# A change to a kernel

A Trainium2 kernel in raw Bass. Each change is traced through the code before it is run; then its result is given, and at the end why.

## The inputs

From the reference program:

~~~python
kernel_name = 'mk_conv_preact_d2_conv_nchw256_r2_e0f8a0'
~~~

The reference program's inputs, by name, type and shape:

~~~text
x: float32 [4, 128, 32, 32]
L0_conv_w_off: float32 [27, 128, 3, 3]
L0_conv_b_off: float32 [27]
L0_conv_weight: float32 [128, 128, 3, 3]
L0_conv_bias: float32 [128]
L0_conv_gamma: float32 [128]
L0_conv_beta: float32 [128]
L1_conv_w1: float32 [128, 128, 3, 3]
L1_conv_gamma1: float32 [128]
L1_conv_beta1: float32 [128]
L1_conv_w2: float32 [128, 128, 3, 3]
L1_conv_gamma2: float32 [128]
L1_conv_beta2: float32 [128]
~~~

## The kernel

This version passes the check below. Parts that the changes do not touch are left out, as marked.

~~~python
from contextlib import ExitStack
import concourse.bass as bass
from concourse import mybir
F32 = mybir.dt.float32
F32R = mybir.dt.float32r
I32 = mybir.dt.int32
ALU = mybir.AluOpType
ACT = mybir.ActivationFunctionType
AX = mybir.AxisListType
B, C, H, W = 4, 128, 32, 32
P = 128
K = 3
TAPS = K * K
HW = H * W
OFFC = 3 * TAPS
GRP = 32
EPS = 1e-5
BIG = 512
# ... lines 19 to 32 left out
WROWS = 8
WGRPS = H // WROWS
SPECULATED = 3
RING = 2
ROWS = H + 2
PW = W + 2
# ... lines 39 to 41 left out
def build(nc, x, w_off, b_off, wd, bias, gamma, beta, w1, g1, be1, w2, g2, be2, out):
# ... lines 43 to 47 left out
    with ExitStack() as ctx:
        def sb(name, shape, dt=F32, of=None):
            return (of or ctx).enter_context(nc.sbuf_tensor(name, shape, dt))
        def sem(name):
            return ctx.enter_context(nc.semaphore(name))
        GN0, GN8, GN1, BN1, BN2 = range(5)
        xs = sb("xs", [P, B, HW])
        xb = sb("xb", [P, B, HW])
        xhi = sb("xhi", [P, RING * ROWS, PW], F32R)
        xlo = sb("xlo", [P, RING * ROWS, PW], F32R)
# ... lines 58 to 60 left out
        q1 = sb("q1", [P, TAPS, P], F32R)
        with ExitStack() as own:
            wscr = sb("wscr", [P, C * TAPS], F32, own)
        q2 = sb("q2", [P, TAPS, P], F32R)
# ... lines 65 to 70 left out
        zpad = sb("zpad", [K * W, 2 * P])
        ident = sb("ident", [P, P])
        g32 = sb("g32", [P, P])
        g16 = sb("g16", [P, P])
# ... lines 75 to 80 stand in the diff
        coli = sb("coli", [P, K * WC], I32)
        rowi = sb("rowi", [P, WR], I32)
        ctab = sb("ctab", [P, K, WC])
        rtab = sb("rtab", [P, WR])
# ... lines 85 to 89 left out
        st = sb("st", [P, 5, 2 * B, 6])
        mv = sb("mv", [P, 5, B, 2])
        nsm = sb("nsm", [P, 5, 10, B])
# ... lines 93 to 120 left out
        r1 = sb("r1", [P, B, HW])
        PS = ctx.enter_context(nc.psum_tensor("PS", [P, 2 * B, BIG], F32))
# ... lines 123 to 127 left out
        Q_PS = PS[:, 2, P:P + K * P]
        FZ_PS = [PS[:, m, 0:P] for m in range(2)]
        FO_PS = [PS[:, 2 + m, 0:P] for m in range(2)]
        x_in = [sem(f"x_in{b}") for b in range(B)]
        woff_in, wd_in, w1_in, w2_in, vec_in, boff_in = (
            sem(n) for n in ("woff_in", "wd_in", "w1_in", "w2_in", "vec_in", "boff_in"))
        gps, consts, dch, pads, zeroed, tabs, tab_ok = (
            sem(n) for n in ("gps", "consts", "dch", "pads", "zeroed", "tabs", "tab_ok"))
        gn_in, gn_mean, gn_dev, gn_msq, gn_var, gn_std, gn_ok = (
            sem(n) for n in ("gn_in", "gn_mean", "gn_dev", "gn_msq", "gn_var", "gn_std", "gn_ok"))
        xhi_ok, xlo_ok, xn_ok = sem("xhi_ok"), sem("xlo_ok"), sem("xn_ok")
        xt_mm, xthi_ok, xtlo_ok, zpad_out = sem("xt_mm"), sem("xthi_ok"), sem("xtlo_ok"), sem("zpad_out")
        xt_out = [sem(f"xt_out{b}") for b in range(B)]
        patch_in = [sem(f"patch_in{i}") for i in range(PATCHES)]
        woff_t, woff_hi, woff_ok = sem("woff_t"), sem("woff_hi"), sem("woff_ok")
        wd_t, wd_hi, wd_ok = sem("wd_t"), sem("wd_hi"), sem("wd_ok")
        off_mm, off_tail, off_sum, off_t = (sem(n) for n in ("off_mm", "off_tail", "off_sum", "off_t"))
        rep_in = [sem(f"rep_in{b}") for b in range(B)]
        mask_ok, far_in, far_t, far_ok = (sem(n) for n in ("mask_ok", "far_in", "far_t", "far_ok"))
        hat_d, hat_a, hat_ok, rowm_ok, vt_ok = (sem(n) for n in ("hat_d", "hat_a", "hat_ok", "rowm_ok", "vt_ok"))
        s_mm, shi_ok, slo_ok = sem("s_mm"), sem("shi_ok"), sem("slo_ok")
        v_mm, vhi_ok, vlo_ok = sem("v_mm"), sem("vhi_ok"), sem("vlo_ok")
        o_mm, y_ok, y_done = sem("o_mm"), sem("y_ok"), sem("y_done")
        tern_fold, tern_ex, tern_in, tern_tr, tern_rd, tern_bc, tern_th, tern_c, tern_b, tern_ok = (
            sem(n) for n in ("tern_fold", "tern_ex", "tern_in", "tern_tr", "tern_rd", "tern_bc", "tern_th",
                             "tern_c", "tern_b", "tern_ok"))
        q_t, q_ok = sem("q_t"), sem("q_ok")
        f_om, f_pos, f_xn, f_xl, f_xw, f_zmm, f_z, f_v, f_s, f_mm, f_y, f_any = (
            sem(n) for n in ("f_om", "f_pos", "f_xn", "f_xl", "f_xw", "f_zmm", "f_z", "f_v", "f_s", "f_mm", "f_y", "f_any"))
# ... lines 157 to 167 stand in the diff
        IN_LOOP = [(n, b) for b in range(B - 1) for n in (GN8, GN1) if (n, b) != (GN1, B - 2)]
        def images(n, b):
            return slice(b, B if n == GN0 and b else b + 1)
        def group_sums(n, b):
            at = images(n, b)
            if n == GN0:
                return PS[:, 6, at], PS[:, 6, B + at.start:B + at.stop]
            bank, col = (2, P) if (n, b) in IN_LOOP else (7, 0)
            col += 4 * (2 * b + (n == GN1))
            return PS[:, bank, col:col + 1], PS[:, bank, col + 2:col + 3]
        def scale_of(n, b):
            return nsm[:, n, 8, b:b + 1]
        def shift_of(n, b):
            return nsm[:, n, 9, b:b + 1]
        def inner(img, b):
            r = b % RING * ROWS + 1
            return img[:, r:r + H, 1:1 + W]
        def plain(b):
            return xb[:, b, :]
        def chunk(m, n):
            return m[:, n // 2, (n % 2) * BIG:(n % 2 + 1) * BIG]
        def ychunk(n):
            return plain(n // 2)[:, (n % 2) * BIG:(n % 2 + 1) * BIG]
        def chunk_rows(img, n):
            r = n // 2 % RING * ROWS + 1 + (n % 2) * (H // 2)
            return img[:, r:r + H // 2, 1:1 + W]
        def square(a):
            return a.rearrange("p (h w) -> p h w", w=W)
# ... lines 196 to 227 left out
        PARTS = ((0, 4), (4, TAPS))
# ... lines 229 to 242 left out
        def _(sp):
            for b in range(B):
                sp.dma_start(xs[:, b, :], x_v[:, b, :]).then_inc(x_in[b], 16)
# ... lines 246 to 280 left out
                store_pixels(b)
                replicate(b)
            for n in range(PATCHES, CHUNKS):
# ... lines 284 to 290 stand in the diff
        @block.gpsimd
        def _(pool):
            g = nc.gpsimd
# ... lines 294 to 308 left out
            for img in (xhi, xlo):
                m = img[:, :, :].bitcast(F32)
                by_image = m.rearrange("p (b r) w -> p b r w", b=RING)
# ... lines 312 to 322 left out
            for i, arrived in enumerate((w1_in, w2_in)):
                pool.wait_ge(arrived, 16)
                n = C * TAPS
                for level in range(FOLDS):
                    src = wraw[i] if level == 0 else fold[i]
                    n //= 2
                    g.tensor_tensor(fold[i][:, 0:n], src[:, 0:n], src[:, n:2 * n], ALU.add).then_inc(tern_fold, 1)
                    pool.wait_ge(tern_fold, FOLDS * i + level + 1)
            def distances(n):
# ... lines 332 to 337 left out
                g.tensor_tensor(hat_rows(n).rearrange("p (y x r) -> p y x r", y=K, x=K),
                                om_at(n, 0).unsqueeze(3).to_broadcast([P, K, K, WR]),
                                rtab[:, :].unsqueeze(1).unsqueeze(1).to_broadcast([P, K, K, WR]), ALU.subtract).then_inc(hat_d, 1)
                g.tensor_tensor(hat_cols(n).rearrange("p (y x j) -> p y x j", y=K, x=K),
                                om_at(n, TAPS).unsqueeze(3).to_broadcast([P, K, K, WC]),
                                ctab[:, :, :].unsqueeze(1).to_broadcast([P, K, K, WC]), ALU.subtract).then_inc(hat_d, 1)
            def outer(n):
# ... lines 345 to 350 left out
                g.tensor_tensor(rowm[:, n % 2, :, :].rearrange("p (y x) r -> p y x r", y=K),
                                hat_rows(n).rearrange("p (y x r) -> p y x r", y=K, x=K),
                                om_at(n, 2 * TAPS).unsqueeze(3).to_broadcast([P, K, K, WR]), ALU.mult).then_inc(rowm_ok, 1)
# ... lines 354 to 356 left out
                g.tensor_tensor(vt[:, n % 2, :, :].rearrange("p t (r j) -> p t r j", r=WR),
                                rowm[:, n % 2, :, :].unsqueeze(3).to_broadcast([P, TAPS, WR, WC]),
                                hat_cols(n).rearrange("p (t j) -> p t j", t=TAPS).unsqueeze(2)
                                .to_broadcast([P, TAPS, WR, WC]), ALU.mult).then_inc(vt_ok, 1)
            def add_y(b, h):
                pool.wait_ge(y_norm, b + 1)
                g.tensor_tensor(chunk(xs, 2 * b + h), chunk(xs, 2 * b + h), ychunk(2 * b + h), ALU.add).then_inc(x1_ok, 1)
            for n in range(-5, CHUNKS):
                if 0 <= n + 3 < CHUNKS:
                    outer(n + 3)
                if n + 5 < CHUNKS:
# ... lines 368 to 381 stand in the diff
            pe.wait_ge(consts, 3)
            pe.wait_ge(woff_in, 16)
            v = woff_raw[:, :].rearrange("o (c k) -> o k c", k=TAPS)
            for k in range(TAPS):
                last = t.transpose(PS[:, 0, k * OFFC:(k + 1) * OFFC], v[:, k, :], ident[0:OFFC, 0:OFFC])
            last.then_inc(woff_t, 1)
            def turn_deformable(m):
# ... lines 389 to 391 left out
                for k in range(K * m, K * m + K):
                    last = t.transpose(PS[:, 1 + m, (k % K) * P:(k % K + 1) * P], v[:, k, :], ident[:, :])
                last.then_inc(wd_t, 1)
            def group_mean(n, b):
                pe.wait_ge(gn_in, order(n, b) + 1)
                t.matmul(group_sums(n, b)[0], (g16 if n == GN8 else g32)[:, :], mv[:, n, images(n, b), 0],
                         start=True, stop=True).then_inc(gn_mean, 1)
            def group_square(n, b):
                pe.wait_ge(gn_dev, order(n, b) + 1)
                t.matmul(group_sums(n, b)[1], (g16 if n == GN8 else g32)[:, :], nsm[:, n, 1, images(n, b)],
                         start=True, stop=True).then_inc(gn_msq, 1)
            group_mean(GN0, 0)
            group_square(GN0, 0)
# ... lines 405 to 444 left out
            def sample(n, u):
# ... lines 446 to 454 left out
                hi, lo = (m[:, n % 2, :].rearrange("k (t q w) -> k q t w", t=TAPS, q=4) for m in (shi, slo))
# ... lines 456 to 462 left out
            def combine(b, k, piece):
# ... lines 464 to 469 left out
                for tap in PIECES[piece]:
                    ky, kx = K - 1 - tap // K, tap % K
                    s = (WROWS * k + ky) % 16
                    hi, lo = (m[:, s:s + WROWS, tap, :] for m in (vhi, vlo))
# ... lines 474 to 478 left out
            def far_turn():
                pe.wait_ge(far_in, 1)
                t.transpose(PS[0:1, 2, P:P + GRP], far[:, B:B + 1], ident[0:GRP, 0:GRP]).then_inc(far_t, 1)
# ... lines 482 to 496 left out
            def beside(n):
# ... lines 498 to 509 left out
                for b in range(B - 1):
                    for m, first in ((GN8, CH * (b + 1) + 3), (GN1, CH * (b + 2) + 1)):
# ... lines 512 to 514 left out
                        if (m, b) in IN_LOOP and n == first + 1:
                            group_square(m, b)
                            return gn_var, order(m, b) + 1
# ... lines 518 to 537 left out
            def conv_part(q, b, h, part, done):
                src, ready = ((xhi, xhi_ok), (xlo, xlo_ok))[part] if done is c1_mm else ((xhi, r1hi_ok), (xlo, r1lo_ok))[part]
                pe.wait_ge(ready, B + b + 1 if done is c1_mm else 2 * b + h + 1 + (h == 0))
                for k in range(TAPS):
                    r = b % RING * ROWS + h * (H // 2) + k // K
                    last = t.matmul(PS[:, 2 * b + h, :], q[:, k, :], src[:, r:r + H // 2, k % K:k % K + W],
# ... lines 544 to 549 stand in the diff
            near = pe.value_load(fari[0:1, 0:1], min_val=0, max_val=1)
            with pe.If(near == 1):
                for n in range(SPECULATED, CHUNKS):
                    slot(n)
                conv_part(q1, 0, 0, 0, c1_mm)
                for piece in range(1, len(PIECES)):
# ... lines 556 to 561 stand in the diff
                pe.wait_ge(vt_ok, SPECULATED + 4)
                n = SPECULATED - 1 + PATCHES
                pe.wait_ge(patch_in[n % PATCHES], patches_through(n))
                pe.sem_inc(v_mm, B * PAIRS - pairs_through(SPECULATED - 1))
# ... lines 566 to 586 left out
                for n, b in IN_LOOP:
                    group_mean(n, b)
                    group_square(n, b)
                pe.wait_ge(gn_var, order(*IN_LOOP[-1]) + 1)
                for step in range(2):
                    tern_sums(step)
                for i in range(2 * K):
                    turn_ternary(i)
# ... lines 595 to 615 stand in the diff
            act.dma_start(woff_raw[:, :], w_off.rearrange(flat)).then_inc(woff_in, 16)
            act.dma_start(wd_raw[:, :], wd.rearrange(flat)).then_inc(wd_in, 16)
# ... lines 618 to 630 stand in the diff
                    act.wait_ge(off_mm if n == GN0 else c1_mm, 2 * (b - RING) + 2)
                a.activation(inner(xhi, b), square(xs[:, b, :]), ACT.Identity, bias=shift_of(n, b),
                             scale=scale_of(n, b)).then_inc(xhi_ok, 1)
            def whole(n, b):
                a.activation(plain(b), xs[:, b, :], ACT.Identity, bias=shift_of(n, b),
                             scale=scale_of(n, b)).then_inc(xn_ok, 1)
            def normalise_y(b):
                act.wait_ge(gn_ok, order(GN8, b) + 1)
                a.activation(plain(b), plain(b), ACT.Identity, bias=shift_of(GN8, b),
                             scale=scale_of(GN8, b)).then_inc(y_norm, 1)
# ... lines 641 to 654 left out
            def hats(n):
# ... lines 656 to 659 left out
                a.activation(v, v, ACT.Relu, scale=-1.0, bias=1.0).then_inc(hat_ok, 1)
            def weights_hi(n, part):
# ... lines 662 to 664 left out
                lo, hi = (P * tap for tap in PARTS[part])
                a.activation(shi[:, n % 2, lo:hi], S_PS[:, lo:hi], ACT.Copy).then_inc(shi_ok, 1)
# ... lines 667 to 673 left out
            def output(b, k):
# ... lines 675 to 677 left out
                a.activation(plain(b)[:, k * WROWS * W:(k + 1) * WROWS * W], O_PS, ACT.Identity, bias=v_bias).then_inc(y_ok, 1)
            def centre_weights(i):
                act.wait_ge(tern_th, 1)
                a.activation(wraw[i][:, :], wraw[i][:, :], ACT.Identity, bias=tw[:, 36 + i:37 + i]).then_inc(tern_c, 1)
            def copy_weights(i):
                act.wait_ge(q_t, i + 1)
                a.activation((q1, q2)[i // K][:, i % K * K:i % K * K + K, :],
                             Q_PS.rearrange("p (k o) -> p k o", k=K), ACT.Copy).then_inc(q_ok, 1)
            def beside(n):
                for b in range(B - 1):
                    if n == CH * (b + 1) + 5:
                        root(GN8, b)
                    if n == CH * (b + 1) + 6:
                        normalise_y(b)
                    if b < B - 2 and n == CH * (b + 2) + 3:
                        root(GN1, b)
                    if b < B - 2 and n == CH * (b + 2) + 4:
                        heads(GN1, b)
                    if b < B - 2 and n == CH * (b + 2) + 5:
                        whole(GN1, b)
                if n in (TERN + 7, TERN + 8):
                    centre_weights(n - TERN - 7)
            def slot(n):
# ... lines 701 to 708 left out
                if n >= 0:
                    sampled_hi(n, 1)
                if n + 2 < CHUNKS:
# ... lines 712 to 717 stand in the diff
            for m in range(K):
                act.wait_ge(wd_t, m + 1)
                a.activation(wdhi[:, K * m:K * m + K, :], PS[:, 1 + m, 0:K * P].rearrange("p (k o) -> p k o", k=K),
                             ACT.Copy).then_inc(wd_hi, 1)
            root(GN0, 1)
            heads(GN0, 1)
            whole(GN0, 1)
            for b in range(2, B):
                for h in range(2):
                    tail(2 * b - 4 + h)
                heads(GN0, b)
                whole(GN0, b)
# ... lines 730 to 742 left out
            a.activation(warm[:, :], warm[:, :], ACT.Sqrt)
# ... lines 744 to 747 left out
            with act.If(near == 1):
                for n in range(SPECULATED, CHUNKS):
                    slot(n)
# ... lines 751 to 756 stand in the diff
                act.wait_ge(o_mm, PIECES_SPECULATED + 1)
                act.sem_inc(hat_ok, CHUNKS - SPECULATED - 4)
                act.wait_ge(shi_ok, 2 * SPECULATED + 4)
# ... lines 760 to 765 left out
                for b in range(B):
                    act.wait_ge(f_xw, b * TAPS * NT * 2) if b else None
                    a.activation(inner(xhi, 0), square(xs[:, b, :]), ACT.Identity, bias=shift_of(GN0, b),
                                 scale=scale_of(GN0, b)).then_inc(f_xn, 1)
                    a.activation(xnt[:, :], xs[:, b, :], ACT.Identity, bias=shift_of(GN0, b),
                                 scale=scale_of(GN0, b)).then_inc(f_xn, 1)
# ... lines 772 to 778 left out
                act.sem_inc(y_done, 1)
                for n, b in IN_LOOP:
                    root(n, b)
                    if n == GN8:
                        normalise_y(b)
                    else:
                        heads(n, b)
                        whole(n, b)
                for i in range(2):
# ... lines 788 to 816 stand in the diff
            steps = [0]
            def link(ins):
                steps[0] += 1
                ins.then_inc(dch, 1)
                dve.wait_ge(dch, steps[0])
# ... lines 822 to 827 stand in the diff
                if a_.shape[-1] == 1:
                    return d.scalar_tensor_tensor(out=out, in0=a_, scalar=a_, in1=c_, op0=ALU.mult, op1=ALU.add)
                link(d.tensor_tensor(scratch, a_, a_, ALU.mult))
                return d.tensor_tensor(out, scratch, c_, ALU.add)
            def deviation(n, b):
                s = small(n, b)
                dve.wait_ge(gn_mean, order(n, b) + 1)
                d.tensor_scalar(s[4], group_sums(n, b)[0], -1.0, None, ALU.mult)
                link(d.tensor_tensor(s[0], mv[:, n, images(n, b), 0], group_sums(n, b)[0], ALU.subtract))
                square_plus(s[1], s[0], mv[:, n, images(n, b), 1], s[3]).then_inc(gn_dev, 1)
# ... lines 838 to 860 stand in the diff
                src = xs[:, b, :] if n != GN8 else plain(b)
                return d.bn_stats(st[:, n, 2 * b + h, :], src[:, h * BIG:(h + 1) * BIG])
            def image_stats(n, b, last=True, halves=(0, 1)):
                for h in halves:
                    ins = half_stats(n, b, h)
                link(ins)
                ins = d.bn_aggr(mv[:, n, b, :], st[:, n, 2 * b:2 * b + 2, :])
                if last:
                    ins.then_inc(gn_in, 1)
            def stats_x1(b):
                dve.wait_ge(x1_ok, 2 * b + 2)
                image_stats(GN1, b)
            def tails(n, b):
                dve.wait_ge(xn_ok, (B if n == GN1 else 0) + b + 1)
                d.tensor_tensor(inner(xlo, b), square(plain(b)), inner(xhi, b), ALU.subtract).then_inc(xlo_ok, 1)
# ... lines 876 to 881 left out
            def weights_sums():
                dve.wait_ge(tern_fold, 2 * FOLDS)
                for i in range(2):
                    d.tensor_reduce(tw[:, 3 * i:3 * i + 1], fold[i][:, 0:C * TAPS >> FOLDS], AX.X, ALU.add)
                dve.wait_ge(tern_ex, 4)
                v = tw[:, 0:6].rearrange("p (i c) -> p i c", c=3)[:, :, 2]
                d.tensor_scalar(v, v, -1.0, None, ALU.mult).then_inc(tern_in, 1)
            def weights_reduce():
# ... lines 890 to 893 left out
                d.tensor_scalar(tw[0:6, 14:20], ident[0:6, 0:6], tw[0:6, 7:8], None, ALU.mult).then_inc(tern_rd, 1)
            def weights_thresholds():
# ... lines 896 to 906 left out
                d.tensor_tensor(upper, top, third, ALU.subtract).then_inc(tern_th, 1)
# ... lines 908 to 913 left out
            def ternary(i):
                dve.wait_ge(tern_b, i + 1)
                d.scalar_tensor_tensor(out=wraw[i][:, :], in0=wraw[i][:, :], scalar=tw[:, 32 + i:33 + i], in1=wscr[:, :],
                                       op0=ALU.is_gt, op1=ALU.subtract).then_inc(tern_ok, 1)
# ... lines 918 to 928 left out
            def largest(b):
                dve.wait_ge(off_t, 2 * b + 2)
                ins = d.tensor_reduce(far[:, b:b + 1], omr[0:GRP, b, 2:2 + H, 0:2 * TAPS], AX.XY, ALU.max,
# ... lines 932 to 939 left out
            def weights_lo(n, part):
                dve.wait_ge(shi_ok, 2 * n + part + 1)
                lo, hi = (P * tap for tap in PARTS[part])
                d.tensor_tensor(slo[:, n % 2, lo:hi], S_PS[:, lo:hi], shi[:, n % 2, lo:hi], ALU.subtract).then_inc(slo_ok, 1)
            def sampled_lo(n, u):
# ... lines 945 to 947 left out
                for src, places in v_parts(n, u):
                    last = d.tensor_tensor(places(vlo), src, places(vhi), ALU.subtract)
                last.then_inc(vlo_ok, 1)
            def beside(n):
# ... lines 952 to 955 left out
                for b in range(B - 1):
# ... lines 957 to 959 left out
                    if n == CH * (b + 1) + 5:
                        scale_shift(GN8, b, v_gamma, v_beta)
                    if b < B - 2:
                        if n == CH * (b + 2):
                            stats_x1(b)
                        if n == CH * (b + 2) + 3:
                            scale_shift(GN1, b)
                        if n == CH * (b + 2) + 6:
                            tails(GN1, b)
                if TERN <= n < TERN + 11 and n not in (TERN + 5, TERN + 6):
                    tern_step(n - TERN)
            def sums_read(n):
# ... lines 972 to 975 left out
                for b in range(B - 1):
                    for m, first in ((GN8, CH * (b + 1) + 3), (GN1, CH * (b + 2) + 1)):
                        if (m, b) in IN_LOOP and n == first:
                            deviation(m, b)
                        if (m, b) in IN_LOOP and n == first + 1:
                            variance(m, b)
            def slot(n):
                if n >= 0:
                    sampled_lo(n, 0)
                    sums_read(n)
                    sampled_lo(n, 1)
                if n + 2 < CHUNKS:
# ... lines 988 to 993 stand in the diff
            variance(GN0, 0)
            scale_shift(GN0, 0)
            dve.wait_ge(woff_hi, 1)
            d.tensor_tensor(woffT[:, :, GRP:GRP + OFFC], PS[:, 0, 0:TAPS * OFFC].rearrange("p (k o) -> p k o", k=TAPS),
                            woffT[:, :, 0:OFFC], ALU.subtract).then_inc(woff_ok, 1)
            dve.wait_ge(x_in[1], 16)
            image_stats(GN0, 1, last=False)
            tails(GN0, 0)
            for b in (2, 3):
                dve.wait_ge(x_in[b], 16)
                image_stats(GN0, b, last=b == B - 1)
# ... lines 1005 to 1007 left out
            link(d.tensor_scalar(ci[:, 3:4], ci[:, 0:1], 5, 1, ALU.logical_shift_right, ALU.bitwise_and))
            deviation(GN0, 1)
            d.tensor_copy(ctab[:, :, :].rearrange("p k j -> p (k j)"), coli[:, :])
            d.tensor_copy(rtab[:, :], rowi[:, :])
            link(d.tensor_copy(cf[:, 1:4], ci[:, 1:4]))
            variance(GN0, 1)
            link(d.scalar_tensor_tensor(out=cf[:, 0:1], in0=cf[:, 2:3], scalar=float(COL0[1]), in1=cf[:, 1:2],
                                        op0=ALU.mult, op1=ALU.subtract))
            scale_shift(GN0, 1)
            d.tensor_scalar(ctab[:, :, :], ctab[:, :, :], cf[:, 0:1], None, ALU.add).then_inc(tab_ok, 1)
            d.tensor_scalar(rtab[:, :], rtab[:, :], cf[:, 3:4], None, ALU.subtract).then_inc(tab_ok, 1)
            for m in range(K):
                dve.wait_ge(wd_hi, m + 1)
                d.tensor_tensor(wdlo[:, K * m:K * m + K, :], PS[:, 1 + m, 0:K * P].rearrange("p (k o) -> p k o", k=K),
                                wdhi[:, K * m:K * m + K, :], ALU.subtract).then_inc(wd_ok, 1)
            tails(GN0, 1)
            def pixels_lo(b):
                dve.wait_ge(xthi_ok, b + 1)
                d.tensor_tensor(xtt[:, b % 2, :, 1, :], T_PS[b % 2], xtt[:, b % 2, :, 0, :], ALU.subtract).then_inc(xtlo_ok, 1)
            def offsets(n):
# ... lines 1028 to 1030 left out
                d.scalar_tensor_tensor(out=omh[:, n % 2, :], in0=OFF_PS[n % 4][0:GRP, :], scalar=boffc[:, 0:1],
                                       in1=omt[:, n % 2, :], op0=ALU.add, op1=ALU.add).then_inc(off_sum, 1)
# ... lines 1033 to 1038 left out
            for n in range(2 * B):
                offsets(n)
                if n in (1, 3):
                    tails(GN0, 2 + n // 2)
# ... lines 1043 to 1050 left out
                slot(n)
            dve.wait_ge(far_ok, 1)
            before = steps[0]
            near = dve.value_load(fari[0:1, 0:1], min_val=0, max_val=1)
# ... lines 1055 to 1060 stand in the diff
                dve.wait_ge(f_om, 4)
                d.tensor_scalar(ci[:, 1:2], ci[:, 0:1], 5, None, ALU.logical_shift_right).then_inc(f_pos, 1)
                dve.wait_ge(f_pos, 1)
                d.tensor_copy(cf[:, 2:3], ci[:, 1:2])
# ... lines 1065 to 1068 left out
                d.tensor_scalar(bxf[:, :], bxf[:, :], cf[:, 1:2], None, ALU.add)
                d.tensor_scalar(rowj[:, :], colf[:, 0:NT], float(TR), cf[:, 2:3], ALU.mult, ALU.add).then_inc(f_pos, 1)
                dve.wait_ge(f_pos, 3)
                for b in range(B):
# ... lines 1073 to 1076 left out
                    d.tensor_tensor(y_, o[:, :, 0:TAPS, :], base, ALU.add)
                    d.tensor_tensor(x_, o[:, :, TAPS:2 * TAPS, :],
                                    bxf[:, :].unsqueeze(1).unsqueeze(3).to_broadcast([P, NT, TAPS, TR]), ALU.add)
# ... lines 1080 to 1082 left out
                for b in range(B):
                    d.memset(plain(b), 0.0).then_inc(f_pos, 1)
                dve.wait_ge(f_pos, 3 + 2 * B)
                for b in range(B):
                    d.tensor_scalar(plain(b), plain(b), v_bias, None, ALU.add).then_inc(f_pos, 1)
# ... lines 1088 to 1091 left out
                for b in range(B):
                    dve.wait_ge(f_xn, 2 * b + 2)
                    d.tensor_tensor(inner(xlo, 0), square(xnt[:, :]), inner(xhi, 0), ALU.subtract).then_inc(f_xl, 1)
                    dve.wait_ge(f_xl, b + 1)
                    with dve.Fori(0, TAPS) as k:
                        it = b * TAPS + k
                        done = [0]
                        def step(ins):
                            done[0] += 1
                            ins.then_inc(f_any, 1)
                            dve.wait_ge(f_any, it * 7 + 1 + done[0])
                        for j in range(NT):
# ... lines 1104 to 1107 left out
                            for part, src in enumerate((xhi, xlo)):
                                d.tensor_copy(xwin[:, part, j % 2, :, :],
                                              src[:, 1 + j * TR:1 + (j + 1) * TR, 1:1 + W]).then_inc(f_xw, 1)
# ... lines 1111 to 1120 left out
                        step(d.tensor_tensor(v, v, mask[at].unsqueeze(3).to_broadcast([P, NT, TR, NT]), ALU.mult))
                        for pt in range(NT):
                            for half in range(2):
# ... lines 1124 to 1126 left out
                                d.tensor_tensor(vany[:, half, :, :].rearrange("p j (a w) -> p j a w", w=W),
                                                r_.unsqueeze(3).to_broadcast([P, 4, TR, W]),
                                                c_.unsqueeze(1).to_broadcast([P, 4, TR, W]), ALU.mult).then_inc(f_v, 1)
# ... lines 1130 to 1134 left out
                            y = plain(b)[:, pt * P:(pt + 1) * P]
                            d.tensor_tensor(y, y, FO_PS[pt % 2], ALU.add).then_inc(f_y, 1)
                dve.wait_ge(y_done, 1)
                half_stats(GN8, B - 1, 0)
                for b in range(B - 1):
                    image_stats(GN8, b)
                    deviation(GN8, b)
                    variance(GN8, b)
                    scale_shift(GN8, b, v_gamma, v_beta)
                    if b < B - 2:
                        stats_x1(b)
                        deviation(GN1, b)
                        variance(GN1, b)
                        scale_shift(GN1, b)
# ... lines 1149 to 1205 stand in the diff
    import numpy as np
    import concourse.bacc as bacc
    from concourse.bass_utils import run_bass_kernel_spmd
    nc = bacc.Bacc("TRN2", target_bir_lowering=False, num_devices=1)
# ... lines 1210 to 1217 left out
~~~

## The check

Each version is built for the chip and then run in the instruction-level simulator with its race detector on. The run must end, and the outputs must be finite and agree with the reference within bounds. A version can fail by a data race, a semaphore race, a deadlock, NaN or inf, wrong values, a read of memory that it has not written, or a refusal by the build. The simulator fills memory that was never written with NaN and refuses most reads of bytes that still belong to an earlier tile.

## Change 1, to the kernel above

~~~diff
--- before.py
+++ after.py
@@ -75,6 +75,7 @@
         ones = sb("ones", [P, P])
         boffc = sb("boffc", [GRP, 1])
         warm = sb("warm", [GRP, 1])
+        eps = sb("eps", [P, 1])
         vec = sb("vec", [P, 8])
         ci = sb("ci", [P, 4], I32)
         cf = sb("cf", [P, 4])
@@ -157,11 +158,9 @@
         y_norm, x1_ok = sem("y_norm"), sem("x1_ok")
         c1_mm, c2_mm = sem("c1_mm"), sem("c2_mm")
         r1_ok, r1hi_ok, r1lo_ok = sem("r1_ok"), sem("r1hi_ok"), sem("r1lo_ok")
-        rx_ok, f_scaled, f_act, f_sum, f_relu, out_done = (
-            sem(n) for n in ("rx_ok", "f_scaled", "f_act", "f_sum", "f_relu", "out_done"))
+        f_scaled, f_relu, out_done = (sem(n) for n in ("f_scaled", "f_relu", "out_done"))
         out_ok = [sem(f"out_ok{n}") for n in range(2 * B)]
-        DVE_CHUNKS, POOL_CHUNKS = range(0, 2 * B, 2), range(1, 2 * B, 2)
-        OUT_ORDER = (0, 2, 1, 4, 3, 6, 5, 7)
+        POOL_CHUNKS = 3
         v_bias, v_gamma, v_beta, v_g1, v_be1, v_g2, v_be2 = (vec[:, i:i + 1] for i in range(7))
         def order(n, b):
             return {GN0: min(b, 1), GN8: 2 + 2 * b, GN1: 3 + 2 * b, BN1: 2 + 2 * B, BN2: 3 + 2 * B}[n]
@@ -284,7 +283,7 @@
                 fetch_patches(n)
             for n in range(CHUNKS - PATCHES, CHUNKS):
                 sp.wait_ge(patch_in[n % PATCHES], patches_through(n))
-            for n in OUT_ORDER:
+            for n in range(2 * B):
                 sp.wait_ge(out_ok[n], 1)
                 sp.dma_start(out_v[:, n // 2, (n % 2) * BIG:(n % 2 + 1) * BIG], ychunk(n)).then_inc(out_done, 16)
             sp.wait_ge(out_done, 16 * 2 * B)
@@ -368,14 +367,9 @@
                     distances(n + 5)
                 if n >= CH and n % CH in (7, 8):
                     add_y(n // CH - 1, n % CH - 7)
-            for n in DVE_CHUNKS:
-                pool.wait_ge(r1_ok, n + 1)
-                g.tensor_tensor(ychunk(n), chunk(r1, n), chunk(xs, n), ALU.add).then_inc(rx_ok, 1)
-            for m, n in enumerate(POOL_CHUNKS):
-                pool.wait_ge(f_act, m + 1)
-                g.tensor_tensor(ychunk(n), ychunk(n), chunk(r1, n), ALU.add).then_inc(f_sum, 1)
-            pool.wait_ge(f_relu, B)
-            g.tensor_tensor(ychunk(n), ychunk(n), chunk(xs, n), ALU.add).then_inc(out_ok[n], 1)
+            for n in range(POOL_CHUNKS):
+                pool.wait_ge(f_relu, n + 1)
+                g.tensor_tensor(ychunk(n), ychunk(n), chunk(xs, n), ALU.add).then_inc(out_ok[n], 1)
         @block.tensor
         def _(pe):
             t = nc.tensor
@@ -544,6 +538,22 @@
                                     start=(k == 0 and part == 0), stop=(k == TAPS - 1 and part == 1))
                 if part:
                     last.then_inc(done, 1)
+            def convolutions():
+                between = {(0, 0): [(group_mean, GN1, B - 2)],
+                           (0, 1): [(group_square, GN1, B - 2), (group_mean, GN8, B - 1)],
+                           (0, 2): [(group_square, GN8, B - 1)],
+                           (1, 2): [(group_mean, GN1, B - 1)], (1, 3): [(group_square, GN1, B - 1)]}
+                for b in range(B):
+                    for m in range(4):
+                        if (b, m) not in ((0, 0), (0, 1)):
+                            conv_part(q1, b, m // 2, m % 2, c1_mm)
+                        if b == 0 and m == 0:
+                            continue
+                        for sums, n, i in between.get((b, m - 1 if b == 0 else m), ()):
+                            sums(n, i)
+                for b in range(B):
+                    for m in range(4):
+                        conv_part(q2, b, m // 2, m % 2, c2_mm)
             for n in range(-2, SPECULATED):
                 slot(n)
             pe.wait_ge(far_ok, 1)
@@ -556,6 +566,7 @@
                     combine(B - 1, WGRPS - 1, piece)
                 conv_part(q1, 0, 0, 1, c1_mm)
                 pe.wait_ge(y_ok, WGRPS * B)
+                convolutions()
             with pe.Else():
                 t.matmul(O_PS, wdhi[:, 0, :], vhi[:, 0:WROWS, TAPS - 1, :], start=False, stop=True).then_inc(o_mm, 1)
                 pe.wait_ge(shi_ok, 2 * SPECULATED + 4)
@@ -595,21 +606,7 @@
                 pe.wait_ge(q_ok, 2 * K)
                 for part in range(2):
                     conv_part(q1, 0, 0, part, c1_mm)
-            between = {(0, 0): [(group_mean, GN1, B - 2)],
-                       (0, 1): [(group_square, GN1, B - 2), (group_mean, GN8, B - 1)],
-                       (0, 2): [(group_square, GN8, B - 1)],
-                       (1, 2): [(group_mean, GN1, B - 1)], (1, 3): [(group_square, GN1, B - 1)]}
-            for b in range(B):
-                for m in range(4):
-                    if (b, m) not in ((0, 0), (0, 1)):
-                        conv_part(q1, b, m // 2, m % 2, c1_mm)
-                    if b == 0 and m == 0:
-                        continue
-                    for sums, n, i in between.get((b, m - 1 if b == 0 else m), ()):
-                        sums(n, i)
-            for b in range(B):
-                for m in range(4):
-                    conv_part(q2, b, m // 2, m % 2, c2_mm)
+                convolutions()
         @block.scalar
         def _(act):
             a = nc.scalar
@@ -618,13 +615,22 @@
             act.wait_ge(zeroed, 2)
             act.dma_start(boffc[0:OFFC, :], b_off.rearrange("(c a) -> c a", a=1)).then_inc(boff_in, 16)
             a.activation(warm[:, :], warm[:, :], ACT.Sqrt)
-            act.wait_ge(zeroed, 3)
+            act.wait_ge(zeroed, 4)
             act.wait_ge(woff_t, 1)
             a.activation(woffT[:, :, 0:OFFC], PS[:, 0, 0:TAPS * OFFC].rearrange("p (k o) -> p k o", k=TAPS),
                          ACT.Copy).then_inc(woff_hi, 1)
             def root(n, b):
-                act.wait_ge(gn_var, order(n, b) + 1)
-                a.activation(nsm[:, n, 3, images(n, b)], nsm[:, n, 2, images(n, b)], ACT.Sqrt).then_inc(gn_std, 1)
+                if n in (GN8, GN1):
+                    act.wait_ge(gn_var, order(n, b) + 1)
+                    a.activation(nsm[:, n, 3, images(n, b)], nsm[:, n, 2, images(n, b)], ACT.Sqrt).then_inc(gn_std, 1)
+                    return
+                if n in (BN1, BN2):
+                    act.wait_ge(gn_in, order(n, b) + 1)
+                    var = mv[:, n, 0:1, 1]
+                else:
+                    act.wait_ge(gn_msq, order(n, b) + 1)
+                    var = group_sums(n, b)[1]
+                a.activation(nsm[:, n, 3, images(n, b)], var, ACT.Sqrt, bias=eps[:, 0:1]).then_inc(gn_std, 1)
             def heads(n, b):
                 act.wait_ge(gn_ok, order(n, b) + 1)
                 if b >= RING:
@@ -712,6 +718,27 @@
                     weights_hi(n + 2, 0)
                     weights_hi(n + 2, 1)
                 beside(n)
+            def finish():
+                root(GN1, B - 2)
+                root(GN8, B - 1)
+                normalise_y(B - 1)
+                heads(GN1, B - 2)
+                whole(GN1, B - 2)
+                root(GN1, B - 1)
+                heads(GN1, B - 1)
+                whole(GN1, B - 1)
+                root(BN1, 0)
+                act.wait_ge(gn_ok, order(BN1, 0) + 1)
+                for n, hi in [(0, 1), (1, 1), (0, 0), (1, 0)] + [(n, hi) for n in range(2, 2 * B) for hi in (1, 0)]:
+                    if hi and n // 2 >= RING:
+                        act.wait_ge(c2_mm, 2 * (n // 2 - RING) + 2)
+                    dst, src, done = ((chunk(r1, n), PS[:, n, :], r1_ok), (chunk_rows(xhi, n), square(PS[:, n, :]), r1hi_ok))[hi]
+                    a.activation(dst, src, ACT.Relu, bias=shift_of(BN1, 0), scale=scale_of(BN1, 0)).then_inc(done, 1)
+                root(BN2, 0)
+                act.wait_ge(gn_ok, order(BN2, 0) + 1)
+                for n in range(2 * B):
+                    act.wait_ge(f_scaled, n + 1)
+                    a.activation(ychunk(n), ychunk(n), ACT.Relu, bias=shift_of(BN2, 0)).then_inc(f_relu, 1)
             root(GN0, 0)
             heads(GN0, 0)
             whole(GN0, 0)
@@ -751,6 +778,7 @@
                 output(B - 1, WGRPS - 1)
                 act.wait_ge(y_ok, WGRPS * B)
                 act.sem_inc(y_done, 1)
+                finish()
             with act.Else():
                 act.wait_ge(vt_ok, SPECULATED + 4)
                 act.wait_ge(hat_d, 2 * SPECULATED + 10)
@@ -788,29 +816,7 @@
                     centre_weights(i)
                 for i in range(2 * K):
                     copy_weights(i)
-            root(GN1, B - 2)
-            root(GN8, B - 1)
-            normalise_y(B - 1)
-            heads(GN1, B - 2)
-            whole(GN1, B - 2)
-            root(GN1, B - 1)
-            heads(GN1, B - 1)
-            whole(GN1, B - 1)
-            root(BN1, 0)
-            act.wait_ge(gn_ok, order(BN1, 0) + 1)
-            for n in range(2 * B):
-                if n // 2 >= RING:
-                    act.wait_ge(c2_mm, 2 * (n // 2 - RING) + 2)
-                for dst, src, done in ((chunk_rows(xhi, n), square(PS[:, n, :]), r1hi_ok), (chunk(r1, n), PS[:, n, :], r1_ok)):
-                    a.activation(dst, src, ACT.Relu, bias=shift_of(BN1, 0), scale=scale_of(BN1, 0)).then_inc(done, 1)
-            root(BN2, 0)
-            act.wait_ge(gn_ok, order(BN2, 0) + 1)
-            for n in POOL_CHUNKS:
-                a.activation(ychunk(n), PS[:, n, :], ACT.Identity, bias=shift_of(BN2, 0),
-                             scale=scale_of(BN2, 0)).then_inc(f_act, 1)
-            for m, n in enumerate(POOL_CHUNKS):
-                act.wait_ge(f_sum, m + 1)
-                a.activation(ychunk(n), ychunk(n), ACT.Relu).then_inc(f_relu, 1)
+                finish()
         @block.vector
         def _(dve):
             d = nc.vector
@@ -822,6 +828,7 @@
             d.memset(warm[:, :], 0.0).then_inc(zeroed, 1)
             d.memset(boffc[:, :], 0.0).then_inc(zeroed, 1)
             d.memset(woffT[:, :, :].bitcast(F32), 0.0).then_inc(zeroed, 1)
+            d.memset(eps[:, :], EPS).then_inc(zeroed, 1)
             def small(n, b):
                 return [nsm[:, n, i, images(n, b)] for i in range(10)]
             def square_plus(out, a_, c_, scratch):
@@ -838,23 +845,33 @@
             def variance(n, b):
                 s = small(n, b)
                 if n in (BN1, BN2):
-                    var = mv[:, n, 0:1, 1]
+                    dve.wait_ge(gn_in, order(n, b) + 1)
                     d.tensor_scalar(s[4], mv[:, n, 0:1, 0], -1.0, None, ALU.mult)
-                else:
+                    d.tensor_scalar(s[7], mv[:, n, 0:1, 1], EPS, -0.5, ALU.add, ALU.mult).then_inc(gn_var, 1)
+                elif n != GN0:
                     dve.wait_ge(gn_msq, order(n, b) + 1)
-                    var = group_sums(n, b)[1]
-                d.tensor_scalar(s[2], var, EPS, None, ALU.add).then_inc(gn_var, 1)
+                    d.tensor_scalar(s[2], group_sums(n, b)[1], EPS, None, ALU.add)
+                    d.tensor_scalar(s[7], group_sums(n, b)[1], EPS, -0.5, ALU.add, ALU.mult).then_inc(gn_var, 1)
             def scale_shift(n, b, weight=None, shift=None):
                 s = small(n, b)
                 dve.wait_ge(gn_std, order(n, b) + 1)
+                if n == GN0:
+                    d.tensor_scalar(s[7], group_sums(n, b)[1], EPS, -0.5, ALU.add, ALU.mult).then_inc(gn_var, 1)
                 link(d.reciprocal(s[5], s[3]))
-                link(d.scalar_tensor_tensor(out=s[6], in0=s[5], scalar=-0.5, in1=s[5], op0=ALU.mult, op1=ALU.mult))
-                link(d.tensor_tensor(s[6], s[6], s[2], ALU.mult))
-                link(d.scalar_tensor_tensor(out=s[8], in0=s[6], scalar=1.5, in1=s[5], op0=ALU.add, op1=ALU.mult))
+                inverse = s[5]
+                if n == GN0 and b:
+                    link(d.tensor_tensor(s[6], s[5], s[5], ALU.mult))
+                    link(d.tensor_tensor(s[1], s[6], s[7], ALU.mult))
+                elif weight is None:
+                    link(d.scalar_tensor_tensor(out=s[1], in0=s[5], scalar=s[5], in1=s[7], op0=ALU.mult, op1=ALU.mult))
+                else:
+                    inverse = s[6]
+                    d.scalar_tensor_tensor(out=s[1], in0=s[5], scalar=s[5], in1=s[7], op0=ALU.mult, op1=ALU.mult)
+                    link(d.tensor_scalar(s[6], s[5], weight, None, ALU.mult))
+                link(d.scalar_tensor_tensor(out=s[8], in0=s[1], scalar=1.5, in1=inverse, op0=ALU.add, op1=ALU.mult))
                 if weight is None:
                     d.tensor_tensor(s[9], s[4], s[8], ALU.mult).then_inc(gn_ok, 1)
                 else:
-                    link(d.tensor_scalar(s[8], s[8], weight, None, ALU.mult))
                     d.scalar_tensor_tensor(out=s[9], in0=s[4], scalar=s[8], in1=shift, op0=ALU.mult,
                                            op1=ALU.add).then_inc(gn_ok, 1)
             def half_stats(n, b, h):
@@ -988,6 +1005,46 @@
                     weights_lo(n + 2, 0)
                     weights_lo(n + 2, 1)
                 beside(n)
+            def finish():
+                stats_x1(B - 2)
+                deviation(GN1, B - 2)
+                variance(GN1, B - 2)
+                dve.wait_ge(y_done, 1)
+                image_stats(GN8, B - 1, halves=(1,))
+                scale_shift(GN1, B - 2)
+                deviation(GN8, B - 1)
+                variance(GN8, B - 1)
+                scale_shift(GN8, B - 1, v_gamma, v_beta)
+                dve.wait_ge(y_norm, B)
+                d.tensor_tensor(xs[:, B - 1, :], xs[:, B - 1, :], plain(B - 1), ALU.add).then_inc(x1_ok, 2)
+                stats_x1(B - 1)
+                tails(GN1, B - 2)
+                deviation(GN1, B - 1)
+                variance(GN1, B - 1)
+                scale_shift(GN1, B - 1)
+                tails(GN1, B - 1)
+                def conv_stats(n, done):
+                    for m in range(2 * B):
+                        dve.wait_ge(done, m + 1)
+                        ins = d.bn_stats(st[:, n, m, :], PS[:, m, :])
+                    link(ins)
+                    d.bn_aggr(mv[:, n, 0, :], st[:, n, :, :]).then_inc(gn_in, 1)
+                conv_stats(BN1, c1_mm)
+                variance(BN1, 0)
+                scale_shift(BN1, 0, v_g1, v_be1)
+                for n in range(2 * B):
+                    dve.wait_ge(r1_ok, n + 1)
+                    d.tensor_tensor(chunk_rows(xlo, n), square(chunk(r1, n)), chunk_rows(xhi, n), ALU.subtract).then_inc(r1lo_ok, 1)
+                conv_stats(BN2, c2_mm)
+                variance(BN2, 0)
+                scale_shift(BN2, 0, v_g2, v_be2)
+                dve.wait_ge(gn_ok, order(BN2, 0) + 1)
+                for n in range(2 * B):
+                    d.scalar_tensor_tensor(out=ychunk(n), in0=PS[:, n, :], scalar=scale_of(BN2, 0), in1=chunk(r1, n),
+                                           op0=ALU.mult, op1=ALU.add).then_inc(f_scaled, 1)
+                for n in range(POOL_CHUNKS, 2 * B):
+                    dve.wait_ge(f_relu, n + 1)
+                    d.tensor_tensor(ychunk(n), ychunk(n), chunk(xs, n), ALU.add).then_inc(out_ok[n], 1)
             dve.wait_ge(x_in[0], 16)
             image_stats(GN0, 0)
             deviation(GN0, 0)
@@ -1055,6 +1112,7 @@
             with dve.If(near == 1):
                 for n in range(SPECULATED, CHUNKS):
                     slot(n)
+                finish()
                 near_steps = steps[0]
             with dve.Else():
                 steps[0] = before
@@ -1149,57 +1207,8 @@
                         tails(GN1, b)
                 for step in range(11):
                     tern_step(step)
+                finish()
                 assert steps[0] == near_steps
-            stats_x1(B - 2)
-            deviation(GN1, B - 2)
-            variance(GN1, B - 2)
-            dve.wait_ge(y_done, 1)
-            image_stats(GN8, B - 1, halves=(1,))
-            scale_shift(GN1, B - 2)
-            deviation(GN8, B - 1)
-            variance(GN8, B - 1)
-            scale_shift(GN8, B - 1, v_gamma, v_beta)
-            dve.wait_ge(y_norm, B)
-            d.tensor_tensor(xs[:, B - 1, :], xs[:, B - 1, :], plain(B - 1), ALU.add).then_inc(x1_ok, 2)
-            stats_x1(B - 1)
-            tails(GN1, B - 2)
-            deviation(GN1, B - 1)
-            variance(GN1, B - 1)
-            scale_shift(GN1, B - 1)
-            tails(GN1, B - 1)
-            def conv_stats(n, done):
-                for m in range(2 * B):
-                    dve.wait_ge(done, m + 1)
-                    ins = d.bn_stats(st[:, n, m, :], PS[:, m, :])
-                link(ins)
-                link(d.bn_aggr(mv[:, n, 0, :], st[:, n, :, :]))
-            conv_stats(BN1, c1_mm)
-            variance(BN1, 0)
-            scale_shift(BN1, 0, v_g1, v_be1)
-            for n in range(2 * B):
-                dve.wait_ge(r1_ok, n + 1)
-                d.tensor_tensor(chunk_rows(xlo, n), square(chunk(r1, n)), chunk_rows(xhi, n), ALU.subtract).then_inc(r1lo_ok, 1)
-            conv_stats(BN2, c2_mm)
-            variance(BN2, 0)
-            scale_shift(BN2, 0, v_g2, v_be2)
-            dve.wait_ge(gn_ok, order(BN2, 0) + 1)
-            def scaled(m):
-                n = DVE_CHUNKS[m]
-                dve.wait_ge(rx_ok, m + 1)
-                d.scalar_tensor_tensor(out=ychunk(n), in0=PS[:, n, :], scalar=scale_of(BN2, 0),
-                                       in1=ychunk(n), op0=ALU.mult, op1=ALU.add).then_inc(f_scaled, 1)
-            scaled(0)
-            for m in range(B):
-                if m < B - 1:
-                    scaled(m + 1)
-                n = DVE_CHUNKS[m]
-                dve.wait_ge(f_scaled, m + 1)
-                d.scalar_tensor_tensor(out=ychunk(n), in0=ychunk(n), scalar=shift_of(BN2, 0),
-                                       in1=chunk(xs, n), op0=ALU.add, op1=ALU.max).then_inc(out_ok[n], 1)
-                if m:
-                    n = POOL_CHUNKS[m - 1]
-                    dve.wait_ge(f_relu, m)
-                    d.tensor_tensor(ychunk(n), ychunk(n), chunk(xs, n), ALU.add).then_inc(out_ok[n], 1)
 _INS = ["x", "L0_conv_w_off", "L0_conv_b_off", "L0_conv_weight", "L0_conv_bias", "L0_conv_gamma", "L0_conv_beta",
         "L1_conv_w1", "L1_conv_gamma1", "L1_conv_beta1", "L1_conv_w2", "L1_conv_gamma2", "L1_conv_beta2"]
 def kernel(**inputs):
~~~

### Trace

1. The hunks, in diff order.
 - H1 adds the SBUF tensor `eps` [P, 1].
 - H2 drops semaphores `rx_ok`, `f_act`, `f_sum` and the lists `DVE_CHUNKS` and `OUT_ORDER`. `POOL_CHUNKS` becomes 3.
 - H3 makes the output stores run in order over `out_ok[0..7]`.
 - H4 leaves the pool adding `xs` to chunks 0..2 after `f_relu`.
 - H5 to H7 put the PE tail into `convolutions()`, called in both branches. It touches banks 0..7, `c1_mm`, `c2_mm`.
 - H8 has ACT wait `zeroed` 4. `root` reads variance from PSUM (GN0) or `mv` (BN) with bias `eps`.
 - H9 to H11 move the ACT tail into `finish()`. The order of xhi and r1 relus over PS banks changes for chunks 0 and 1, and the BN2 tail is new.
 - H12 memsets `eps`. H13 reworks `variance` and `scale_shift` over nsm rows 1, 2, 5..8 and `gn_var`.
 - H14 to H16 move the DVE tail into `finish()`, with a new `conv_stats` that increments `gn_in`.

2. `eps`: who writes it first? `d.memset(eps[:, :], EPS).then_inc(zeroed, 1)` is the fourth printed `zeroed` increment, after warm, boffc and woffT. ACT passes `act.wait_ge(zeroed, 4)` before any `root`. The older wait of 2 still covers warm and boffc. `eps` itself holds 4 bytes per partition. This closes at `act.wait_ge(zeroed, 4)`.

3. Semaphore counts.
 - `gn_in`: GN0 gives 2 (b=0 and b=3), GN8 and GN1 give 8, so 10. `conv_stats(BN1)` gives 11, and `order(BN1, 0) + 1` = 11. BN2 gives 12 against 12.
 - `gn_var`: for GN0 the increment moved to `scale_shift`, one per call, so 2. Eight more come from GN8/GN1, then BN1 makes 11. `root(GN8, 0)` waits `order + 1` = 3, which its own `variance` supplies.
 - `gn_std`: every root adds one, and `scale_shift` waits order + 1.
 
 The counts agree.

4. Bank 6 for GN0: can ACT's new read collide with PE or DVE? `act.wait_ge(gn_msq, order(n, b) + 1)` follows the square matmul. DVE's next read of that bank is behind `dve.wait_ge(gn_std, ...)`. The matmul of `group_mean(GN0, 1)` needs `gn_in` 2, which DVE raises only after `scale_shift(GN0, 0)`, and that call has read the bank and waited for ACT. For b=1, deviation's reads precede `gn_dev`, hence also `gn_msq`. Later users of bank 6 are among lines left out. `gn_var` 2 now comes after both reads, so a wait on it would still protect them.

5. The `scale_shift` chain. With r = 1/std, s[7] = -0.5(v+eps), s[1] = r·r·s[7], and s[8] = (s[1]+1.5)·r, or times r·weight in the weighted case.
 - The Trainium skill warns that the Vector engine's drain does not make a same-engine read-after-write safe without a semaphore. s[7] is written before the linked reciprocal, and s[1] before the linked s[6]. Both reads come after a wait on a later instruction of the strict-FIFO queue.
 - GN0 with b=1 has width 3, so it uses two `tensor_tensor` ops instead of a [P,1] scalar; the other callers have width 1.
 - s[1] was PE's operand in `group_square`. It is overwritten only after `gn_msq` has been met directly or through ACT.
 
 This closes at `link(d.reciprocal(s[5], s[3]))`.

6. Branch bodies. DVE sets `near_steps` after `finish()` and the far branch asserts after its own `finish()`. Both add the same number of links, so the equality holds. The PE prefix conv (0,0) is in both branches, and `convolutions()` skips `(0, 0), (0, 1)`, leaving `c1_mm` with one increment per chunk. No added wait is left without its producer here.

7. ACT BN1 relus. The list is `[(0, 1), (1, 1), (0, 0), (1, 0)]` and then (n,1),(n,0) for n = 2..7. The tuple is `((chunk(r1, n), PS[:, n, :], r1_ok), (chunk_rows(xhi, n), ..., r1hi_ok))[hi]`, so hi=1 is xhi.
 - First trips: PS bank 0 → xhi, `r1hi_ok` 1. Bank 1 → xhi, `r1hi_ok` 2. Bank 0 → r1, `r1_ok` 1. Bank 1 → r1, `r1_ok` 2.
 - Middle: n=4 waits `c2_mm` 2, then xhi (`r1hi_ok` 5), then r1 (`r1_ok` 5).
 - Last: n=7 waits `c2_mm` 4, then xhi 8, r1 8.
 
 DVE's xlo for n waits `r1_ok` n+1, by which time xhi n is written, so xlo is sound.

8. Does PE wait for ACT's second read of bank 0 before overwriting it? `conv_part(q2, 0, 0, 0, c2_mm)` picks `(xhi, r1hi_ok)` and waits `2 * b + h + 1 + (h == 0)` = 0+0+1+1 = 2. After that comes `t.matmul(PS[:, 2 * b + h, :], ...)` into bank 0 with `start=(k == 0 and part == 0)` true. There is no `r1_ok` wait in `conv_part`, nor in the q2 loop of `convolutions()`.
 - `r1hi_ok` reaches 2 at ACT's second instruction. ACT's third instruction, `PS[:, 0, :]` → `chunk(r1, 0)`, is issued afterwards, and nothing PE has awaited covers its completion.
 - In the old loop each n did xhi then r1. The sequence was xhi0, r1_0, xhi1, so `r1hi_ok` 2 implied through ACT's FIFO that the r1 read of bank 0 was finished. The new order removes exactly that.
 - Earlier PE waits do not help. The c1 convolutions ended before BN1's statistics, so PE is normally parked at `r1hi_ok` ≥ 2 and released just as ACT begins that read.
 
 This suspicion stays open to a failure: an ACT read and a PE write of bank 0 on the same partitions, unordered. The Trainium skill's PSUM page calls two engines on one bank and quadrant at once a collision, and the same bytes are also being overwritten.

9. The neighbouring banks.
 - Bank 1 is written by the h=1 parts, after part 1 of h=0, which waits `r1lo_ok` 2. DVE raises that only after `r1_ok` 2, so ACT's r1 read of bank 1 is over.
 - Bank 2 waits `r1hi_ok` 4, and r1 of chunk 2 precedes xhi of chunk 3 in ACT's list.
 - Bank 3 is covered by `r1lo_ok` 4.
 
 Only bank 0 is exposed.

10. The output tail. `f_scaled` n+1 precedes ACT's relu on `ychunk(n)`, and `f_relu` n+1 precedes the add on pool (n = 0..2) or DVE (n = 3..7). `out_ok[n]` gets one increment each and the stores wait for it. Arithmetic: relu(scale·conv + r1 + shift) + xs, which matches the old `max` form. No pool operand is in PSUM. This part closes.

11. Weighing. The counts, the chain, the branches and the output tail hold. Bank 0 at the start of the second convolution is the single fault, and no semaphore orders it on any schedule. Wrong r1 values could follow, but the race detector should meet the unordered accesses first. The forecast is a data race between PE's first q2 matmul into `PS[:, 0, :]` and ACT's relu of that bank into `r1`.

Verdict before the run: it fails with a data race (chance of passing: 4 in 100).

### Result

The version failed with a data race.

~~~text
PsumBankConflict: PSUM bank conflict (core 0): PE WRITE(PS) and the earlier Activation READ(PS) both use PSUM bank 0, partitions 0-31, and nothing orders them: the earlier instruction is Activation instruction #311 and engine PE is only synchronized with Activation instructions through #310.
Prior Instruction I-4986 : ACT Activation out=[dt.float32@r1_set:[[4096, 128], [1, 512]]] in=[dt.float32@PS_set:[[4096, 128], [1, 512]], dt.float32@nsm_set+156:[[200, 128], [1, 1]], dt.float32@nsm_set+152:[[200, 128], [1, 1]], 0] func=ActivationFunctionType.Relu  update:S[r1_ok]++1
Current Instruction I-2833 :  PE Matmult wait:S[r1hi_ok]>=2 out=[dt.float32@PS_set:[[4096, 128], [1, 512]]] in=[dt.float32r@xhi_set:[[2312, 128], [34, 16], [1, 32]], dt.float32r@q2_set:[[1152, 128], [1, 128]]] start_tensor_calc=True stop_tensor_calc=False tile_size=(128, 128) tile_position=(0, 0) 
~~~

## Trying a fix

Step 8 found this fault: Activation instruction #311 is the Relu of bank 0 into `r1`, and the matmul's wait `r1hi_ok`>=2 reaches only #310. PE needs `r1_ok` 1 before the second convolution; waiting there keeps the new relu order.

~~~diff
--- before.py
+++ after.py
@@ -552,4 +552,5 @@
                         for sums, n, i in between.get((b, m - 1 if b == 0 else m), ()):
                             sums(n, i)
+                pe.wait_ge(r1_ok, 1)
                 for b in range(B):
                     for m in range(4):
~~~

The first `r1_ok` increment comes from the relu that reads bank 0, so the matmul now follows that read in both branches. ACT reaches it without any `c2_mm` wait, so no cycle forms. Later increments come from the same engine in order. Banks 1 to 3 hold by step 9. The remaining risk is a fault in the new BN2 tail, which the first run never reached. Chance of passing: 90 in 100.

The patched version passed the check.

The pass confirms that waiting for `r1_ok` 1 orders the read and the overwrite, and the new BN2 tail passed too; the patched version was not run on a chip. This is a cure: one wait in `convolutions()` serves both branches. It gives up starting the first q2 matmul before ACT's third relu ends. Placing `(0, 0)` before `(1, 1)` in ACT's list would also mend it, at the cost of the new relu order.

## Why change 1 failed

The deciding rule, applied by the simulator's message and stated by the Trainium skill's PSUM page, is that two engines using one bank and quadrant must be ordered. Before the change, each chunk's xhi relu was followed by its r1 relu, so ACT's queue order made the second xhi increment imply that bank 0 was free. That page says overlap raises `PSUM_COLLISION` and mostly gives the reader wrong data, so a chip could give wrong values too where the two accesses overlap (not run).

The trace in hindsight. Step 8 decided it. One statement there is false: "The c1 convolutions ended before BN1's statistics". `conv_stats` waits `done, m + 1`, so the first `bn_stats` needs only `c1_mm` 1; it is the final aggregation, and hence the scale ACT uses, that follows all 8. The conclusion is unaffected. Recounted, the waits for banks 1 to 3 in step 9 (`r1lo_ok` 2, `r1hi_ok` 4, `r1lo_ok` 4) hold. Step 4 leaves later users of bank 6 to left-out lines. The patched version's pass found no fault in the `scale_shift` chain or the output tail under the simulator. The trace named no second fault, and none appeared.

To carry over. When relus that evacuate PSUM are reordered on one engine, recheck the waits that guard each bank's overwrite: the waits that the writer has passed must together still imply that every read of that bank has finished, including reads that increment a different semaphore.
